# A change to a kernel

A Trainium2 kernel in raw Bass. Each change is traced through the code before it is run; then its result is given, and at the end why.

## The inputs

From the reference program:

~~~python
kernel_name = 'mk_seq_postln_d1_jaxref_r4_d4c86f'
_drawn_inputs = setup_inputs
def setup_inputs(seed: int=0):
    np.random.seed(seed)
    _w = jnp.asarray
    def _L0_attn_setup():
        import jax, jax.numpy as jnp
        import numpy as np
        B, T, D = (2, 512, 1024)
        H = 32
        HKV = 1
        HD = D // H
        key = jax.random.key(seed)
        ks = jax.random.split(key, 9)
        s = lambda fan_in: 1.0 / np.sqrt(fan_in)
        return {'x': jax.random.normal(ks[0], (B, T, D), dtype=jnp.float32), 'wq_w': jax.random.normal(ks[1], (H * HD, D), dtype=jnp.float32) * s(D), 'wq_b': jax.random.normal(ks[2], (H * HD,), dtype=jnp.float32) * 0.02, 'wk_w': jax.random.normal(ks[3], (HKV * HD, D), dtype=jnp.float32) * s(D), 'wk_b': jax.random.normal(ks[4], (HKV * HD,), dtype=jnp.float32) * 0.02, 'wv_w': jax.random.normal(ks[5], (HKV * HD, D), dtype=jnp.float32) * s(D), 'wv_b': jax.random.normal(ks[6], (HKV * HD,), dtype=jnp.float32) * 0.02, 'wo_w': jax.random.normal(ks[7], (D, H * HD), dtype=jnp.float32) * s(H * HD), 'wo_b': jax.random.normal(ks[8], (D,), dtype=jnp.float32) * 0.02}
    _L0_attn_in = _L0_attn_setup()
    def _L0_ffn_setup():
        import jax, jax.numpy as jnp
        import numpy as np
        FP8_MAX = 448.0
        EPS = 1e-12
        key = jax.random.key(seed)
        kx, kw = jax.random.split(key)
        x = jax.random.normal(kx, (8, 512, 1024), dtype=jnp.float32)
        weight = jax.random.normal(kw, (1024, 1024), dtype=jnp.float32) * 0.02
        return {'x': x, 'weight': weight}
    _L0_ffn_in = _L0_ffn_setup()
    _d = {'L0_attn_x': _L0_attn_in['x'], 'L0_attn_wq_w': _L0_attn_in['wq_w'], 'L0_attn_wq_b': _L0_attn_in['wq_b'], 'L0_attn_wk_w': _L0_attn_in['wk_w'], 'L0_attn_wk_b': _L0_attn_in['wk_b'], 'L0_attn_wv_w': _L0_attn_in['wv_w'], 'L0_attn_wv_b': _L0_attn_in['wv_b'], 'L0_attn_wo_w': _L0_attn_in['wo_w'], 'L0_attn_wo_b': _L0_attn_in['wo_b'], 'L0_ffn_weight': _L0_ffn_in['weight']}
    _x0 = _d['L0_attn_x']
    _d['L0_attn_x'] = jax.random.normal(jax.random.fold_in(jax.random.key(seed), 1), (2, 2048, 1024), dtype=_x0.dtype)
    del _x0
    return _d
def setup_inputs(seed=0):
    import zlib
    import numpy as np
    out = dict(_drawn_inputs(seed))
    spreads = {}
    factors = {'L0_attn_wq_b': 31.818, 'L0_attn_wk_b': 64.0, 'L0_attn_wo_b': 3.015}
    for name, (base, spread) in spreads.items():
        noise = np.random.default_rng([zlib.crc32(name.encode()), seed]).standard_normal(out[name].shape)
        drawn = base * np.exp(spread * noise) if base else spread * noise
        out[name] = jnp.asarray(drawn.astype(out[name].dtype))
    for name, factor in factors.items():
        out[name] = (out[name] * factor).astype(out[name].dtype)
    return out
~~~

## The kernel

This version passes the check below. Parts that the changes do not touch are left out, as marked.

~~~python
from contextlib import ExitStack
import concourse.bass as bass
from concourse import mybir
F32 = mybir.dt.float32
F32R = mybir.dt.float32r
BF16 = mybir.dt.bfloat16
I32 = mybir.dt.int32
ALU = mybir.AluOpType
ACT = mybir.ActivationFunctionType
AX = mybir.AxisListType
RMAX = bass.bass_isa.ReduceOp.max
P = 128
FP8_MAX = 448.0
SCALE_EPS = 1e-12
# ... lines 15 to 17 left out
def build(nc, x_t, x, w_qkv, b_qkv, w_o, b_o, w_f, out, B, T, H):
    D = x.shape[1]
    HD = D // H
    KT = D // P
    NB = 512
    TB = B * T // NB
    JB = T // NB
    QT = NB // P
    TT = T // P
    TILES = B * TT
    HG = P // HD
    G = H // HG
    MT = G + 1
    NH = D // 512
    SR = 3 * HD
    SM = SR + 2
    SCALE = float(HD) ** -0.5
    SAFE_NORMS = (EXP_SAFE / SCALE) ** 2
    SLOTS = QT
    REPS = HD // HG
# ... lines 38 to 49 stand in the diff
    ctx = ExitStack()
    def sem(name):
        return ctx.enter_context(nc.semaphore(name))
    with ctx:
        def sb(name, shape, dt=F32, stack=ctx):
            return stack.enter_context(nc.sbuf_tensor(name, shape, dt))
# ... lines 56 to 58 left out
        amax_x = sb("amax_x", [P, TILES])
        amax_w = sb("amax_w", [P, KT])
        small = sb("small", [P, 32])
        exponent = sb("exponent", [P, 1])
        flag = sb("flag", [P, 1], I32)
        with ExitStack() as s:
            w_hi = sb("w_hi", [P, MT, KT, P], F32R, s)
            w_lo = sb("w_lo", [P, MT, KT, P], F32R, s)
            xt_raw = sb("xt_raw", [P, KT, NB], F32, s)
            xt_hi = sb("xt_hi", [P, 2, KT, NB], F32R, s)
            xt_lo0 = sb("xt_lo0", [P, KT, NB], F32R, s)
            with ExitStack() as s_stage:
                w_stage = sb("w_stage", [P, 2, KT, P], F32, s_stage)
            xt_lo1 = sb("xt_lo1", [P, KT, NB], F32R, s)
            kv = sb("kv", [P, TB, NB], F32, s)
            bias = sb("bias", [P, MT], F32, s)
            head_sum = sb("head_sum", [P, P], F32R, s)
            raw = sb("raw", [P, 2, NB], F32, s)
            sq = sb("sq", [P, 2, NB], F32R, s)
            part_hi = sb("part_hi", [P, 2, NB], F32R, s)
            part_lo = sb("part_lo", [P, 2, NB], F32R, s)
            wf_tile = sb("wf_tile", [P, D], F32, s)
# ... lines 81 to 107 stand in the diff
                end_res = sb("end_res", [P, QT, D], F32, s_end)
                end_hi = sb("end_hi", [P, 2, KT, P], F32R, s_end)
                end_lo = sb("end_lo", [P, 2, KT, P], F32R, s_end)
            s.enter_context(nc.sbuf_tensor("prob_place", [P, SLOTS, HG, NB], F32))
# ... lines 112 to 125 stand in the diff
            xs_hi = sb("xs_hi", [P, 2, KT, P], F32R, s)
            xs_lo = sb("xs_lo", [P, 2, KT, P], F32R, s)
            y2 = sb("y2", [P, 2, D], F32, s)
            stats2 = sb("stats2", [P, 2, NH, 6], F32, s)
            moments2 = sb("moments2", [P, 2, 4], F32, s)
        bank = ctx.enter_context(nc.psum_tensor("bank", [P, 8, 512], F32))
# ... lines 132 to 142 left out
        qkv_done = sem("qkv_done")
        raw_ready = sem("raw_ready")
        sq_ready = sem("sq_ready")
        norm_done = sem("norm_done")
        norm_read = sem("norm_read")
# ... lines 148 to 154 stand in the diff
        v_turned = sem("v_turned")
        kv_sent = sem("kv_sent")
        bound_steps = sem("bound_steps")
        bound_all = sem("bound_all")
        flag_ready = sem("flag_ready")
# ... lines 160 to 168 left out
        wo_in = [sem("wo_in0"), sem("wo_in1")]
        wo_hi_cut, wo_cut = sem("wo_hi_cut"), sem("wo_cut")
# ... lines 171 to 179 left out
        den_done = sem("den_done")
# ... lines 181 to 186 left out
        y_done = sem("y_done")
        y_read = sem("y_read")
        res_in = sem("res_in")
        end_in = [sem(f"end_in{t}") for t in range(QT)]
        res_ready = sem("res_ready")
# ... lines 192 to 200 stand in the diff
        t_done = sem("t_done")
        t_hi = sem("t_hi")
        t_lo = sem("t_lo")
        f_done = sem("f_done")
        f_read = sem("f_read")
        ln2 = sem("ln2")
        y_sent = [sem("y_sent0"), sem("y_sent1")]
        SEQ_STEPS = G * QT * JB * (JB + 1) // 2
        SEQ_GROUPS = JB * G
        def key_tiles(j):
            return QT * (j + 1)
        def group(b, j, gp, r):
            return b * SEQ_GROUPS + (j * G + r) + gp * 2
        def step(b, j, gp, r):
            n = key_tiles(j)
            return b * SEQ_STEPS + (G * QT * j * (j + 1) // 2 + r * n) + gp * (2 * n)
        def projected(b, j, gp):
# ... lines 218 to 240 left out
        def one(ap):
            return ap.rearrange("p a n -> p (a n)")
# ... lines 243 to 246 left out
        def _(sp):
# ... lines 248 to 257 left out
            for m in range(1, MT):
                load_w(m)
            sp.dma_start(wf_tile[:], w_f[:, 0]).then_inc(wf_tile_in, 16)
            with sp.Fori(1, TB) as tb:
                for half in range(2):
                    k = slice(half * KT // 2, (half + 1) * KT // 2)
                    sp.wait_ge(xt_cut, tb * 2 + (half + 1))
                    sp.dma_start(xt_raw[:, k], x_t[bass.ds(tb, 1), :, k].rearrange("a p k n -> p (a k) n")).then_inc(xt_in, 16)
# ... lines 266 to 272 stand in the diff
                sp.dma_start(wo_stage[:, k % 2], w_o[:, k]).then_inc(wo_in[k % 2], 16)
            for s in part_sent:
                sp.wait_ge(s, 32 * (TB * G // 2 + 1))
            sp.wait_ge(kv_sent, 16 * (2 * B + TB))
            sp.wait_ge(zeros_sent, 32 * H * TB // P)
# ... lines 278 to 281 left out
            with sp.If(needed == 1):
                q_hi_m = q_hi_d.rearrange("t (h p) n -> h p t n", p=HD)
                q_lo_m = q_lo_d.rearrange("t (h p) n -> h p t n", p=HD)
                with sp.Fori(0, B) as b:
                    blocks = bass.ds(b * JB, JB)
                    sp.wait_ge(m_turned, b * H + 2)
                    sp.dma_start(k_m[:].bitcast(F32).rearrange("r (t n) -> r t n", n=NB), k_st_d[blocks].rearrange("t r n -> r t n")).then_inc(m_k_in, 16)
# ... lines 289 to 296 left out
                sp.wait_ge(m_sent, 32 * JB * (B * H + 1))
            sp.sem_inc(attend_go, 1)
            sp.dma_start(bo[:], b_o).then_inc(bo_in, 16)
# ... lines 300 to 302 left out
            def load_q(n, slot):
                heads = bass.ds(n * HG, HG)
                sp.dma_start(q_st[0:HD, slot].bitcast(F32), q_hi_h[heads].rearrange("h p n -> p h n")).then_inc(q_in, 16)
                sp.dma_start(q_st[HD:2 * HD, slot].bitcast(F32), q_lo_h[heads].rearrange("h p n -> p h n")).then_inc(q_in, 16)
                sp.dma_start(q_st[2 * HD:SR, slot].bitcast(F32), q_hi_h[heads].rearrange("h p n -> p h n")).then_inc(q_in, 16)
                sp.dma_start(q_st[SR:SM, slot].bitcast(F32), max_h[:, heads]).then_inc(q_in, 16)
                wait_apart(sp, q_in, n * 64 + 64)
            with sp.Fori(0, B) as b:
                sp.wait_ge(den_done, b * SEQ_GROUPS + 2)
                blocks = bass.ds(b * JB, JB)
                sp.dma_start(k_st[0:SR].bitcast(F32).rearrange("r (t n) -> r t n", n=NB), k_st_d[blocks].rearrange("t r n -> r t n")).then_inc(kv_in, 16)
# ... lines 314 to 319 stand in the diff
                        sp.wait_ge(ln1, tile * LN + LN)
                        sp.dma_start(res[:], x_tiles[bass.ds(tile, 1)].rearrange("a p d -> p (a d)")).then_inc(res_in, 16)
                    for r in range(2):
# ... lines 323 to 328 stand in the diff
                pairs_of_groups(sp, b, body)
                for t in range(QT):
                    tile = projected(b, JB, t)
                    if t == 0:
# ... lines 333 to 344 stand in the diff
            for i in range(2):
                sp.wait_ge(y_sent[i], 16 * (TILES // 2 + 1))
        @block.gpsimd
        def _(pool):
# ... lines 349 to 364 left out
            def inverse_deviation(moments, done, before):
                wait_apart(pool, done, before + (NH + 1))
                nc.gpsimd.tensor_scalar(moments[:, 1:2], moments[:, 1:2], LN_EPS, None, ALU.add).then_inc(done, 1)
                wait_apart(pool, done, before + (NH + 2))
                nc.gpsimd.tensor_tensor(moments[:, 2:3], moments[:, 1:2], exponent[:], ALU.pow).then_inc(done, 1)
            with pool.Fori(0, TB // 2) as i:
                for r in range(2):
                    tb = i * 2 + r
                    wait_apart(pool, qkv_done, tb * MT + MT)
                    if r == 1:
                        pool.wait_ge(w_cut, MT)
                    for half in range(2):
# ... lines 377 to 381 left out
                        nc.gpsimd.tensor_tensor(xt_lo[r][:, k], xt_raw[:, k], xt_hi[:, r, k].bitcast(F32), ALU.subtract).then_inc(xt_cut, 1)
            for k in range(KT):
                pool.wait_ge(wo_hi_cut, k + 1)
                nc.gpsimd.tensor_tensor(wo_lo[:, k], wo_stage[:, k % 2], wo_hi[:, k].bitcast(F32), ALU.subtract).then_inc(wo_cut, 1)
            pool.wait_ge(bound_steps, 4)
            nc.gpsimd.partition_all_reduce(small[:, 3:6], small[:, 0:3], P, RMAX).then_inc(bound_all, 1)
            pool.wait_ge(attend_go, 1)
            nc.gpsimd.memset(k_st[SR:SM].bitcast(F32), -1.0).then_inc(fixed, 1)
# ... lines 390 to 395 left out
            nc.gpsimd.affine_select(out=spread[:].rearrange("p c (h d) -> p (c h) d", d=HD), in_=spread[:].rearrange("p c (h d) -> p (c h) d", d=HD),
                                    compare_op=ALU.not_equal, fill=1.0, base=0, pattern=[[-REPS, QT * HG], [0, HD]], channel_multiplier=1).then_inc(fixed, 1)
            pool.wait_ge(fixed, FIXED)
            pool.wait_ge(bo_in, 16)
            with pool.Fori(0, B) as b:
                def body(j, gp, first, last):
                    if j > 0:
                        tile = projected(b, j, gp)
                        pool.wait_ge(res_in, stored_alone(b, j, gp) * 16 + 16)
                        nc.gpsimd.tensor_tensor(res[:], res[:], bo[:], ALU.add).then_inc(res_ready, 1)
                        wait_apart(pool, att_hi_cut, tile + 1)
                        heads = att[:, (j - 1) % 2 * G:(j - 1) % 2 * G + G, bass.ds(gp * P, P)]
                        nc.gpsimd.tensor_tensor(att_lo[:], heads, att_hi[:].bitcast(F32), ALU.subtract).then_inc(att_cut, 1)
# ... lines 409 to 417 left out
                    if j > 0:
                        inverse_deviation(moments[:, 0], ln1, tile * LN + LN)
                pairs_of_groups(pool, b, body)
                for t in range(QT):
                    tile = projected(b, JB, t)
                    pool.wait_ge(att_hi_cut, tile + 1)
                    heads = att[:, (JB - 1) % 2 * G:(JB - 1) % 2 * G + G, t * P:(t + 1) * P]
                    nc.gpsimd.tensor_tensor(end_lo[:, t % 2], heads, end_hi[:, t % 2].bitcast(F32), ALU.subtract).then_inc(att_cut, 1)
                    pool.wait_ge(end_in[t], b * 16 + 16)
                    nc.gpsimd.tensor_tensor(end_res[:, t], end_res[:, t], bo[:], ALU.add).then_inc(res_ready, 1)
                    if t >= 1:
                        inverse_deviation(moments[:, (t - 1) % 2], ln1, (tile - 1) * LN + LN)
# ... lines 430 to 436 stand in the diff
                wait_apart(pool, t_done, n + 1)
# ... lines 438 to 444 stand in the diff
                    clip(i, r + 2)
                    inverse_deviation(moments2[:, r % 2], ln2, (i * 4 + r) * LN2)
            i = TILES // 4 - 1
            for r in range(4):
                if r < 2:
                    clip(i, r + 2)
                inverse_deviation(moments2[:, r % 2], ln2, (i * 4 + r) * LN2)
        @block.scalar
        def _(act):
            act.sem_inc(raw_ready, 2)
            act.sem_inc(sq_ready, 2)
            act.sem_inc(p_done, 2)
            act.sem_inc(pv_moved, 2)
# ... lines 458 to 464 stand in the diff
                for i in range(TB * H // P):
                    act.dma_start(max_d[c].rearrange("t h n -> (t h) n")[i * P:(i + 1) * P], zeros[:]).then_inc(zeros_sent, 16)
            act.wait_ge(b_in, 16)
            def send(tb, m):
                act.wait_ge(lo_cut, tb * G + (m + 3))
                rows = slice(m * P, (m + 1) * P)
                act.dma_start(q_hi_d[bass.ds(tb, 1), rows].rearrange("a p n -> p (a n)"), part_hi[:, m % 2].bitcast(F32)).then_inc(part_sent[m % 2], 16)
                act.dma_start(q_lo_d[bass.ds(tb, 1), rows].rearrange("a p n -> p (a n)"), part_lo[:, m % 2].bitcast(F32)).then_inc(part_sent[m % 2], 16)
            with act.Fori(0, TB) as tb:
                for m in range(MT):
                    act.wait_ge(qkv_done, tb * MT + (m + 1 + 2 * MT))
                    if m == G:
                        nc.scalar.activation(one(kv[:, bass.ds(tb, 1)]), bank[:, KV_BANK], ACT.Identity, bias=bias[:, m:m + 1]).then_inc(raw_ready, 1)
                    else:
                        u = tb * G + m
                        act.wait_ge(lo_cut, u + 1)
                        nc.scalar.activation(raw[:, m % 2], bank[:, m % 2], ACT.Identity, bias=bias[:, m:m + 1]).then_inc(raw_ready, 1)
                        act.wait_ge(norm_done, u + 1)
# ... lines 483 to 505 stand in the diff
                act.sem_inc(m_sent, 32 * JB)
                with act.Fori(0, B) as b:
                    with act.Fori(0, H) as h:
                        act.wait_ge(m_lo_cut, b * H + h + 2)
                        for c, part in ((0, max_hi), (1, max_lo)):
                            for j in range(JB):
                                act.dma_start(max_d[c].rearrange("t h (q p) -> (t h) q p", p=P)[bass.ds(b * (JB * H) + j * H + h, 1)].rearrange("a q p -> (a q) p"),
                                              part[j * QT:(j + 1) * QT].bitcast(F32)).then_inc(m_sent, 16)
            with act.Fori(0, B) as b:
                act.wait_ge(end_sent, b * (16 * QT) + 16 * QT)
                act.wait_ge(ln1, b * (TT * LN) + LN)
                def body(j, gp, first, last):
                    for r in range(2):
                        s0 = step(b, j, gp, r)
                        for t in range(key_tiles(j)):
# ... lines 521 to 527 left out
                            if t == 1 and not (first and r == 0):
                                act.wait_ge(pv_done, s0 + SLOTS)
                                nc.scalar.activation(group_before(j, gp, r), bank[:, 4 + (1 - r)], ACT.Copy).then_inc(pv_moved, 1)
                            if j > 0 and r == 0 and t == key_tiles(j) // 2 - 1:
                                act.wait_ge(att_ready, b * SEQ_GROUPS + (j * G + 2))
                                act.wait_ge(y_done, projected(b, j, gp) * 2 + 4)
                                heads = att[:, (j - 1) % 2 * G:(j - 1) % 2 * G + G, bass.ds(gp * P, P)]
                                nc.scalar.activation(att_hi[:], heads, ACT.Copy).then_inc(att_hi_cut, 1)
                pairs_of_groups(act, b, body)
                act.wait_ge(pv_done, (b + 1) * SEQ_STEPS + SLOTS)
                nc.scalar.activation(att[:, (JB - 1) % 2 * G + G - 1], bank[:, 5], ACT.Copy).then_inc(pv_moved, 1)
                def end_store(t):
                    tile = projected(b, JB, t)
                    act.wait_ge(ln1, tile * LN + (LN + 6))
                    act.dma_start(x1_d[bass.ds(tile, 1)].rearrange("a p d -> p (a d)"), end_res[:, t]).then_inc(end_sent, 16)
                for t in range(QT):
                    act.wait_ge(att_ready, b * SEQ_GROUPS + (SEQ_GROUPS + 2))
                    act.wait_ge(y_done, projected(b, JB, t) * 2 + 2)
                    heads = att[:, (JB - 1) % 2 * G:(JB - 1) % 2 * G + G, t * P:(t + 1) * P]
                    nc.scalar.activation(end_hi[:, t % 2], heads, ACT.Copy).then_inc(att_hi_cut, 1)
                    if t >= 2:
# ... lines 549 to 556 stand in the diff
                act.wait_ge(f_done, n + 1)
                nc.scalar.activation(xs_hi[:, r % 2].rearrange("p k n -> p (k n)"),
                                     bank[:, 2 * (r % 2):2 * (r % 2) + 2].rearrange("p k n -> p (k n)"), ACT.Copy).then_inc(t_hi, 1)
            def store(r, n):
                act.wait_ge(ln2, n * LN2 + 6)
                act.dma_start(out_tiles[bass.ds(n, 1)].rearrange("a p d -> p (a d)"), y2[:, r % 2]).then_inc(y_sent[r % 2], 16)
            upper(0, 0)
            with act.Fori(0, TILES // 4 - 1) as i:
# ... lines 565 to 567 left out
            i = TILES // 4 - 1
# ... lines 569 to 573 left out
        def _(dve):
# ... lines 575 to 579 left out
            def normalise(z, moments, done, before):
                dve.wait_ge(done, before + (NH + 3))
                nc.vector.tensor_scalar(z, z, moments[:, 0:1], moments[:, 2:3], ALU.subtract, ALU.mult).then_inc(done, 1)
# ... lines 583 to 588 left out
            dve.sem_inc(ln1, LN)
            dve.sem_inc(t_lo, 2)
            dve.sem_inc(f_read, 4)
            for m in range(MT):
# ... lines 593 to 595 left out
                nc.vector.tensor_tensor(w_lo[:, m], w_stage[:, m % 2], w_hi[:, m].bitcast(F32), ALU.subtract).then_inc(w_cut, 1)
            def norm(tb, m):
                dve.wait_ge(norm_done, tb * G + (m + 3))
                nc.vector.reduce_max(norms[:, bass.ds(tb, 1), m:m + 1].rearrange("p a b -> p (a b)"), bank[:, 2 + m % 2], AX.X).then_inc(norm_read, 1)
            with dve.Fori(0, TB) as tb:
                for m in range(G):
                    u = tb * G + m
                    dve.wait_ge(raw_ready, tb * MT + (m + 3))
                    dve.wait_ge(part_sent[m % 2], tb * (16 * G) + 32 * (m // 2 + 1))
                    nc.vector.tensor_copy(part_hi[:, m % 2], raw[:, m % 2]).then_inc(hi_cut, 1)
                    dve.wait_ge(hi_cut, u + 1)
                    nc.vector.tensor_tensor(part_lo[:, m % 2], raw[:, m % 2], part_hi[:, m % 2].bitcast(F32), ALU.subtract).then_inc(lo_cut, 1)
                    if m >= 1:
                        norm(tb, m - 1)
                    if m == 1:
# ... lines 611 to 630 stand in the diff
            dve.wait_ge(norm_read, TB * G + 2)
            dve.wait_ge(k_norm_read, TB)
            dve.wait_ge(wf_tile_read, KT + 1)
            nc.vector.memset(small[:, 0:3], 0.0).then_inc(bound_steps, 1)
            dve.wait_ge(bound_steps, 1)
            nc.vector.tensor_reduce(small[:, 0:1], norms[:, :, 0:G], AX.XY, ALU.max).then_inc(bound_steps, 1)
            nc.vector.tensor_reduce(small[0:HD, 1:2], one(norms[0:HD, :, G:MT]), AX.X, ALU.max).then_inc(bound_steps, 1)
            nc.vector.tensor_reduce(small[:, 2:3], amax_w[:], AX.X, ALU.max).then_inc(bound_steps, 1)
            dve.wait_ge(bound_all, 1)
# ... lines 640 to 645 stand in the diff
                dve.sem_inc(m_s_read, 2)
                dve.sem_inc(m_lo_cut, 1)
                dve.wait_ge(project_over, 1)
                with dve.Fori(0, B) as b:
                    with dve.Fori(0, H) as h:
                        n = b * H + h
                        for q in range(TT):
                            scores = bank[:, 4 * (q % 2):4 * (q % 2) + 4].rearrange("p a n -> p (a n)")[:, 0:(q + 1) * P]
                            dve.wait_ge(m_s_done, n * TT + (q + 1))
                            nc.vector.reduce_max(row_max[:, q:q + 1], scores, AX.X).then_inc(m_s_read, 1)
                        dve.wait_ge(m_turned, n + 3)
                        dve.wait_ge(m_sent, n * (32 * JB) + 32 * JB)
                        nc.vector.tensor_copy(max_hi[:], bank[0:TT, 0, 0:P]).then_inc(m_hi_cut, 1)
                        dve.wait_ge(m_hi_cut, n + 1)
                        nc.vector.tensor_tensor(max_lo[:], bank[0:TT, 0, 0:P], max_hi[:].bitcast(F32), ALU.subtract).then_inc(m_lo_cut, 1)
            def invert(n):
                dve.wait_ge(den_done, n + 3)
                nc.vector.reciprocal(r_den[:], bank[:, DEN_BANK, 0:P]).then_inc(den_read, 1)
            def normalise_group(n, slot):
                dve.wait_ge(spread_done, n + 1)
                dve.wait_ge(pv_moved, n + 3)
                nc.vector.tensor_tensor(slot, slot, bank[:, DEN_BANK], ALU.mult).then_inc(att_ready, 1)
            def add_residual(z, tile, half, y_bank):
                cols = slice(half * 512, (half + 1) * 512)
                dve.wait_ge(y_done, tile * 2 + (half + 5))
                dve.wait_ge(res_ready, tile + 1)
                nc.vector.tensor_tensor(z[:, cols], bank[:, y_bank], z[:, cols], ALU.add).then_inc(y_read, 1)
            def largest(z, tile):
                dve.wait_ge(ln1, tile * LN + (LN + 6))
                nc.vector.tensor_reduce(amax_x[:, bass.ds(tile, 1)], z, AX.X, ALU.max, apply_absolute_value=True).then_inc(ln1, 1)
            with dve.Fori(0, B) as b:
                def body(j, gp, first, last):
                    for r in range(2):
                        n, s0 = group(b, j, gp, r), step(b, j, gp, r)
                        NT = key_tiles(j)
                        dve.wait_ge(den_done, n + 1)
                        for t in range(NT):
                            off = first_query(j, t)
                            if t >= 1:
                                dve.wait_ge(p_done, s0 * 2 + (2 * t + 4))
                                if t >= QT * j:
                                    dve.wait_ge(masked, n * QT + (t - QT * j + 1))
                                new = prob[:, t % SLOTS, :, off:NB]
                                if t == 1:
                                    if off > 0:
                                        nc.vector.tensor_copy(acc[:, r, :, 0:off], prob[:, 0, :, 0:off])
                                    nc.vector.tensor_tensor(acc[:, r, :, off:NB], prob[:, 0, :, off:NB], new, ALU.add).then_inc(acc_done, 2)
                                else:
                                    dve.wait_ge(acc_done, s0 + (t + SLOTS))
                                    nc.vector.tensor_tensor(acc[:, r, :, off:NB], acc[:, r, :, off:NB], new, ALU.add).then_inc(acc_done, 1)
                            if t == 2 and not (first and r == 0):
# ... lines 697 to 702 stand in the diff
                                    add_residual(res[:], tile, 0, Y_BANK)
                                if r == 1 and t == min(NT // 2 + 3, NT - 1):
                                    add_residual(res[:], tile, 1, Y_BANK)
                                    dve.wait_ge(y_read, tile * 2 + 4)
                                    moments_of(res[:], stats[:, 0], moments[:, 0], ln1, tile * LN + LN)
                                if r == 1 and t == NT - 1:
                                    normalise(res[:], moments[:, 0], ln1, tile * LN + LN)
                                    largest(res[:], tile)
                pairs_of_groups(dve, b, body)
                invert(b * SEQ_GROUPS + (SEQ_GROUPS - 1))
                normalise_group(b * SEQ_GROUPS + (SEQ_GROUPS - 1), att[:, (JB - 1) % 2 * G + G - 1])
                def end_normalise(t):
                    tile = projected(b, JB, t)
                    normalise(end_res[:, t], moments[:, t % 2], ln1, tile * LN + LN)
                    largest(end_res[:, t], tile)
                for t in range(QT):
                    tile = projected(b, JB, t)
                    for half in range(2):
                        add_residual(end_res[:, t], tile, half, Y_BANK - half)
                    dve.wait_ge(y_read, tile * 2 + 4)
                    if t >= 1:
                        end_normalise(t - 1)
                    moments_of(end_res[:, t], stats[:, t % 2], moments[:, t % 2], ln1, tile * LN + LN)
# ... lines 726 to 753 stand in the diff
                nc.vector.tensor_tensor(xs_lo[:, r % 2].rearrange("p k n -> p (k n)"),
                                        bank[:, 2 * (r % 2):2 * (r % 2) + 2].rearrange("p k n -> p (k n)"),
                                        xs_hi[:, r % 2].rearrange("p k n -> p (k n)").bitcast(F32), ALU.subtract).then_inc(t_lo, 1)
            def finish(i, r, n):
                s = r % 2
                z = y2[:, s]
                dve.wait_ge(f_done, n + 3)
                dve.wait_ge(y_sent[s], i * 32 + 16 * (r // 2 + 1))
                nc.vector.scalar_tensor_tensor(out=z, in0=bank[:, 4 + 2 * s:4 + 2 * s + NH].rearrange("p a n -> p (a n)"), scalar=small[:, 19:20],
                                               in1=x1[:, r], op0=ALU.mult, op1=ALU.add).then_inc(f_read, 1)
# ... lines 764 to 770 stand in the diff
                    finish(i, r, i * 4 + r)
            i = TILES // 4 - 1
            for r in range(4):
                if r < 3:
# ... lines 775 to 777 left out
        def _(pe):
            THREE = ((0, 0), (1, 0), (0, 1))
            pe.sem_inc(qkv_done, 2 * MT)
            pe.sem_inc(norm_done, 2)
            pe.sem_inc(s_done, 1)
            pe.sem_inc(pv_done, SLOTS)
            pe.sem_inc(den_done, 2)
            pe.sem_inc(y_done, 4)
# ... lines 786 to 788 left out
            def norm(tb, m):
                pe.wait_ge(sq_ready, tb * G + (m + 3))
                pe.wait_ge(norm_read, tb * G + (m + 1))
                nc.tensor.matmul(bank[:, 2 + m % 2], head_sum[:], sq[:, m % 2], start=True, stop=True).then_inc(norm_done, 1)
            with pe.Fori(0, TB // 2) as i:
                for r in range(2):
                    tb = i * 2 + r
                    for m in range(MT):
                        pe.wait_ge(w_cut, m + 1)
                        if m < G:
                            pe.wait_ge(sq_ready, tb * G + (m + 1))
                        else:
                            pe.wait_ge(raw_ready, tb * MT + 2)
# ... lines 802 to 808 left out
                        last.then_inc(qkv_done, 1)
                        if m >= 1:
                            norm(tb, m - 1)
            pe.wait_ge(raw_ready, TB * MT + 2)
            pe.wait_ge(sq_ready, TB * G + 2)
# ... lines 814 to 818 left out
            pe.wait_ge(norm_read, TB * G + 2)
            for tb in range(TB):
# ... lines 821 to 823 left out
                nc.tensor.matmul(bank[:, 2 + tb % 2], head_sum[0:HD, :], sq[0:HD, tb % 2], start=True, stop=True).then_inc(k_norm_done, 1)
            pe.wait_ge(flag_ready, 1)
            needed = pe.value_load(flag[0:1, 0:1], min_val=0, max_val=1)
            with pe.If(needed == 1):
                pe.sem_inc(m_turned, 2)
                with pe.Fori(0, B) as b:
                    wait_apart(pe, m_k_in, b * 16 + 16)
                    with pe.Fori(0, H // 2) as hp:
                        for r in range(2):
# ... lines 833 to 848 left out
                            nc.tensor.transpose(bank[0:TT, 0, 0:P], row_max[:], ident[:]).then_inc(m_turned, 1)
            pe.wait_ge(fixed, FIXED)
            def half_projection(hi, lo, half, y_bank, part, parts):
# ... lines 852 to 857 left out
                if part == parts - 1:
                    last.then_inc(y_done, 1)
            with pe.Fori(0, B) as b:
# ... lines 861 to 867 left out
                def denominators(n, r):
# ... lines 869 to 873 left out
                    last.then_inc(den_done, 1)
# ... lines 875 to 880 left out
                pe.wait_ge(q_in, b * (SEQ_GROUPS * 64) + 64)
                scores(b * SEQ_STEPS, 0, 0, 0)
                def body(j, gp, first, last_pair):
                    NT = key_tiles(j)
                    for r in range(2):
                        n, s0 = group(b, j, gp, r), step(b, j, gp, r)
                        for t in range(NT):
# ... lines 888 to 896 left out
                            if t >= QT * j:
                                pe.wait_ge(masked, n * QT + (t - QT * j + 1))
# ... lines 899 to 917 left out
                for t in range(QT):
                    tile = projected(b, JB, t)
                    pe.wait_ge(att_cut, tile + 1)
                    for half in range(2):
                        if t == 0 and half == 0:
                            pe.wait_ge(y_read, tile * 2 + 2)
                            pe.wait_ge(att_ready, b * SEQ_GROUPS + (SEQ_GROUPS + 2))
# ... lines 925 to 927 left out
            def turn(r, n):
                pe.wait_ge(sim_ready, n * 2 + 2)
# ... lines 930 to 933 left out
            def product(r, n):
                pe.wait_ge(t_lo, n + 3)
                pe.wait_ge(f_read, n + 3)
                for h in range(NH):
                    cols = slice(h * 512, (h + 1) * 512)
                    for k in range(KT):
                        pe.wait_ge(wf_cut, k + 1)
# ... lines 941 to 944 left out
            pe.wait_ge(y_read, 2 * TILES + 2)
# ... lines 946 to 957 left out
def kernel(L0_attn_x, L0_attn_wq_w, L0_attn_wq_b, L0_attn_wk_w, L0_attn_wk_b, L0_attn_wv_w, L0_attn_wv_b,
# ... lines 959 to 963 left out
    B, T, D = x.shape
# ... lines 965 to 986 left out
~~~

## The check

Each version is built for the chip and then run in the instruction-level simulator with its race detector on. The run must end, and the outputs must be finite and agree with the reference within bounds. A version can fail by a data race, a semaphore race, a deadlock, NaN or inf, wrong values, a read of memory that it has not written, or a refusal by the build. The simulator fills memory that was never written with NaN and refuses most reads of bytes that still belong to an earlier tile.

## Change 1, to the kernel above

~~~diff
--- before.py
+++ after.py
@@ -38,12 +38,14 @@
     FIXED = 4 + HG
     LN = 7
     LN2 = 6
+    assert KT == B * G // 2
     assert HG == 4 and NH == 2 and TB == KT and G == 2 * QT and JB % 2 == 0 and TILES % 4 == 0
     q_hi_d = nc.dram_tensor("q_hi_d", (TB, H * HD, NB), F32).ap()
     q_lo_d = nc.dram_tensor("q_lo_d", (TB, H * HD, NB), F32).ap()
     k_st_d = nc.dram_tensor("k_st_d", (TB, SR, NB), F32).ap()
     v_d = nc.dram_tensor("v_d", (TB, P, QT, HD), F32).ap()
     max_d = nc.dram_tensor("max_d", (2, TB, H, NB), F32).ap()
+    wf_sim_d = nc.dram_tensor("wf_sim_d", (P, KT, D), F32).ap()
     x1_d = nc.dram_tensor("x1_d", (TILES, P, D), F32).ap()
     x_tiles = x.rearrange("(n p) d -> n p d", p=P)
     out_tiles = out.rearrange("(n p) d -> n p d", p=P)
@@ -81,27 +83,28 @@
             v_t = sb("v_t", [P, TB, QT, HD], F32, s)
             norms = sb("norms", [P, TB, MT], F32, s)
             centre = sb("centre", [P, B], F32, s)
+            centre_part = sb("centre_part", [P, TB], F32, s)
             zeros = sb("zeros", [P, NB], F32, s)
+            wo_stage = sb("wo_stage", [P, 2, D], F32, s)
             xt_lo = (xt_lo0, xt_lo1)
             k_hi = xt_hi[:, :, 0:JB]
             k_lo = [lo[:, 0:JB] for lo in xt_lo]
         with ExitStack() as s:
             wo_hi = sb("wo_hi", [P, KT, D], F32R, s)
+            bo = sb("bo", [P, D], F32, s)
             wo_lo = sb("wo_lo", [P, KT, D], F32R, s)
-            with ExitStack() as s_stage:
-                wo_stage = sb("wo_stage", [P, 2, D], F32, s_stage)
+            res = sb("res", [P, D], F32, s)
             with ExitStack() as s_maxima:
                 q_m = sb("q_m", [SR, 2, T], F32R, s_maxima)
                 k_m = sb("k_m", [SR, T], F32R, s_maxima)
                 row_max = sb("row_max", [P, TT], F32, s_maxima)
                 max_hi = sb("max_hi", [TT, P], F32R, s_maxima)
                 max_lo = sb("max_lo", [TT, P], F32R, s_maxima)
-            bo = sb("bo", [P, D], F32, s)
-            res = sb("res", [P, D], F32, s)
             k_st = sb("k_st", [SM, T], F32R, s)
             v_sb = sb("v_sb", [P, TT, HD], F32, s)
             q_st = sb("q_st", [SM, 2, HG, NB], F32R, s)
             acc = sb("acc", [P, 2, HG, NB], F32, s)
+            att = sb("att", [P, 2 * G, NB], F32, s)
             with ExitStack() as s_prob:
                 prob = sb("prob", [P, SLOTS, HG, NB], F32, s_prob)
             with ExitStack() as s_end:
@@ -112,14 +115,16 @@
             head_col = sb("head_col", [P, HG, HD], F32, s)
             spread = sb("spread", [P, QT, P], F32, s)
             r_den = sb("r_den", [P, P], F32, s)
-            att = sb("att", [P, 2 * G, NB], F32, s)
+            wf_piece = sb("wf_piece", [P, D], F32, s)
             att_hi = sb("att_hi", [P, KT, P], F32R, s)
             att_lo = sb("att_lo", [P, KT, P], F32R, s)
             stats = sb("stats", [P, 2, NH, 6], F32, s)
             moments = sb("moments", [P, 2, 4], F32, s)
         with ExitStack() as s:
             wf_hi = sb("wf_hi", [P, KT, D], F32R, s)
+            s.enter_context(nc.sbuf_tensor("bo_place", [P, D], F32))
             wf_lo = sb("wf_lo", [P, KT, D], F32R, s)
+            s.enter_context(nc.sbuf_tensor("res_place", [P, D], F32))
             wf = sb("wf", [P, KT, D], F32, s)
             x1 = sb("x1", [P, 4, D], F32, s)
             x_sim = sb("x_sim", [P, 2, D], F32, s)
@@ -148,7 +153,10 @@
         hi_cut = sem("hi_cut")
         lo_cut = sem("lo_cut")
         part_sent = [sem("part_sent0"), sem("part_sent1")]
-        k_steps = sem("k_steps")
+        k_summed = sem("k_summed")
+        centred = sem("centred")
+        k_cut = sem("k_cut")
+        v_copied = sem("v_copied")
         k_sq = sem("k_sq")
         k_norm_done = sem("k_norm_done")
         k_norm_read = sem("k_norm_read")
@@ -192,9 +200,12 @@
         ln1 = sem("ln1")
         x1_sent = sem("x1_sent")
         end_sent = sem("end_sent")
+        piece_in = sem("piece_in")
+        piece_clip = sem("piece_clip")
+        piece_sent = sem("piece_sent")
         wf_in = [sem(f"wf_in{k}") for k in range(KT)]
         scale_steps = sem("scale_steps")
-        wf_clip, wf_hi_cut, wf_cut = sem("wf_clip"), sem("wf_hi_cut"), sem("wf_cut")
+        wf_hi_cut, wf_cut = sem("wf_hi_cut"), sem("wf_cut")
         g_all = sem("g_all")
         x1_in = [sem(f"x1_in{i}") for i in range(4)]
         sim_ready = sem("sim_ready")
@@ -266,7 +277,6 @@
                     wait_apart(sp, xt_in, tb * 32 + 16 * (half + 1))
                 sp.wait_ge(wf_tile_read, tb + 1)
                 sp.dma_start(wf_tile[:], one(w_f[:, bass.ds(tb, 1)])).then_inc(wf_tile_in, 16)
-            sp.wait_ge(qkv_done, (TB + 2) * MT)
             for k in range(KT):
                 if k >= 2:
                     sp.wait_ge(wo_cut, k - 1)
@@ -314,6 +324,10 @@
                 sp.dma_start(v_sb[:].rearrange("p (t q) d -> p t (q d)", q=QT), v_d[blocks].rearrange("t p q d -> p t (q d)")).then_inc(kv_in, 16)
                 load_q(b * SEQ_GROUPS, 0)
                 def body(j, gp, first, last):
+                    if j == 0:
+                        piece = b * (G // 2) + gp
+                        sp.wait_ge(piece_sent, piece * 16 + 16)
+                        sp.dma_start(wf_piece[:], one(w_f[:, bass.ds(piece, 1)])).then_inc(piece_in, 16)
                     if j > 0:
                         tile = projected(b, j, gp)
                         sp.wait_ge(x1_sent, stored_alone(b, j, gp) * 16 + 16)
@@ -323,6 +337,9 @@
                         if not (last and r == 1):
                             sp.wait_ge(s_done, step(b, j, gp, r) * 2 + 1)
                             load_q(group(b, j, gp, r) + 1, 1 - r)
+                    if j == 0:
+                        sp.wait_ge(piece_clip, piece * 2 + 2)
+                        sp.dma_start(one(wf_sim_d[:, bass.ds(piece, 1)]), wf_piece[:]).then_inc(piece_sent, 16)
                     if j > 0:
                         sp.wait_ge(ln1, tile * LN + (LN + 6))
                         sp.dma_start(x1_d[bass.ds(tile, 1)].rearrange("a p d -> p (a d)"), res[:]).then_inc(x1_sent, 16)
@@ -333,12 +350,15 @@
                         sp.wait_ge(pv_done, (b + 1) * SEQ_STEPS + SLOTS)
                         sp.wait_ge(acc_done, (b + 1) * SEQ_STEPS + SLOTS)
                     sp.dma_start(end_res[:, t], x_tiles[bass.ds(tile, 1)].rearrange("a p d -> p (a d)")).then_inc(end_in[t], 16)
+            sp.wait_ge(den_done, B * SEQ_GROUPS + 2)
+            sp.wait_ge(piece_sent, 16 * (KT + 1))
+            for k in range(KT):
+                sp.dma_start(wf[:, k], wf_sim_d[:, k]).then_inc(wf_in[k], 16)
+            sp.wait_ge(x1_sent, 16 * (TILES - B * QT + 1))
+            for r in range(4):
+                sp.dma_start(x1[:, r], x1_d[r]).then_inc(x1_in[r], 16)
             sp.wait_ge(end_sent, 16 * QT * (B + 1))
-            sp.wait_ge(x1_sent, 16 * (TILES - B * QT + 1))
-            sp.wait_ge(ln1, LN * (TILES + 1))
-            for k in range(KT):
-                sp.dma_start(wf[:, k], w_f[:, k]).then_inc(wf_in[k], 16)
-            with sp.Fori(0, TILES // 4) as i:
+            with sp.Fori(1, TILES // 4) as i:
                 for r in range(4):
                     sp.wait_ge(f_read, i * 4 + r + 1)
                     sp.dma_start(x1[:, r], x1_d[bass.ds(i * 4 + r, 1)].rearrange("a p d -> p (a d)")).then_inc(x1_in[r], 16)
@@ -430,7 +450,8 @@
                 inverse_deviation(moments[:, (QT - 1) % 2], ln1, projected(b, JB, QT - 1) * LN + LN)
             pool.wait_ge(scale_steps, 1)
             nc.gpsimd.partition_all_reduce(small[:, 9:10], small[:, 8:9], P, RMAX).then_inc(g_all, 1)
-            pool.wait_ge(scale_steps, 5)
+            pool.wait_ge(scale_steps, 4)
+            pool.wait_ge(sim_ready, 2)
             def clip(i, r):
                 n = i * 4 + r
                 pool.wait_ge(x1_in[r % 4], i * 16 + 16 * (r // 4 + 1))
@@ -438,7 +459,6 @@
                 nc.gpsimd.tensor_scalar(x_sim[:, r % 2], x1[:, r % 4], small[:, 14:15], FP8_MAX, ALU.mult, ALU.min).then_inc(sim_ready, 1)
                 wait_apart(pool, sim_ready, n * 2 + 1)
                 nc.gpsimd.tensor_scalar(x_sim[:, r % 2], x_sim[:, r % 2], -FP8_MAX, None, ALU.max).then_inc(sim_ready, 1)
-            clip(0, 0)
             clip(0, 1)
             with pool.Fori(0, TILES // 4 - 1) as i:
                 for r in range(4):
@@ -458,7 +478,7 @@
             for s in part_sent:
                 act.sem_inc(s, 32)
             act.sem_inc(end_sent, 16 * QT)
-            for s in (x1_sent, *y_sent):
+            for s in (x1_sent, piece_sent, *y_sent):
                 act.sem_inc(s, 16)
             act.wait_ge(consts, 5)
             for c in range(2):
@@ -483,23 +503,22 @@
                         nc.scalar.activation(sq[:, m % 2], bank[:, m % 2], ACT.Square, bias=bias[:, m:m + 1]).then_inc(sq_ready, 1)
                     if m >= 1:
                         send(tb, m - 1)
+            act.wait_ge(norm_done, TB * G + 2)
             for tb in range(TB):
-                b = tb // JB
-                act.wait_ge(k_steps, 5 * b + 3)
-                act.wait_ge(norm_done, TB * G + 2)
+                act.wait_ge(wo_in[tb % 2], 16 * (tb // 2 + 1))
+                act.wait_ge(qkv_done, (TB + 2) * MT)
+                nc.scalar.activation(wo_hi[:, tb], wo_stage[:, tb % 2], ACT.Copy).then_inc(wo_hi_cut, 1)
+                act.wait_ge(centred, tb // JB + 1)
                 if tb >= 2:
                     act.wait_ge(k_norm_done, tb - 1)
                 nc.scalar.activation(sq[0:HD, tb % 2], kv[0:HD, tb], ACT.Square).then_inc(k_sq, 1)
-            act.wait_ge(k_steps, 5 * B + 1)
+            act.wait_ge(v_copied, 1)
             act.dma_start(v_d.rearrange("t p q d -> p t (q d)"), v_t[:].rearrange("p t q d -> p t (q d)")).then_inc(kv_sent, 16 * TB)
             for b in range(B):
-                act.wait_ge(k_steps, 5 * (b + 1))
+                act.wait_ge(k_cut, 2 * (b + 1))
                 blocks = slice(b * JB, (b + 1) * JB)
                 act.dma_start(k_st_d[blocks, 0:2 * HD].rearrange("t r n -> r t n"), k_hi[0:2 * HD, b].bitcast(F32)).then_inc(kv_sent, 16)
                 act.dma_start(k_st_d[blocks, 2 * HD:SR].rearrange("t r n -> r t n"), k_lo[b][2 * HD:SR].bitcast(F32)).then_inc(kv_sent, 16)
-            for k in range(KT):
-                act.wait_ge(wo_in[k % 2], 16 * (k // 2 + 1))
-                nc.scalar.activation(wo_hi[:, k], wo_stage[:, k % 2], ACT.Copy).then_inc(wo_hi_cut, 1)
             act.wait_ge(flag_ready, 1)
             needed = act.value_load(flag[0:1, 0:1], min_val=0, max_val=1)
             with act.If(needed == 1):
@@ -549,8 +568,9 @@
                         end_store(t - 2)
                 end_store(QT - 2)
                 end_store(QT - 1)
+            act.wait_ge(y_done, 2 * TILES + 4)
             for k in range(KT):
-                act.wait_ge(wf_clip, 2 * k + 2)
+                act.wait_ge(wf_in[k], 16)
                 nc.scalar.activation(wf_hi[:, k], wf[:, k], ACT.Copy).then_inc(wf_hi_cut, 1)
             def upper(r, n):
                 act.wait_ge(t_done, n + 3)
@@ -611,20 +631,24 @@
                         dve.wait_ge(wf_tile_in, tb * 16 + 16)
                         nc.vector.tensor_reduce(amax_w[:, bass.ds(tb, 1)], wf_tile[:], AX.X, ALU.max, apply_absolute_value=True).then_inc(wf_tile_read, 1)
                 norm(tb, G - 1)
-            dve.wait_ge(raw_ready, TB * MT + 2)
+                dve.wait_ge(raw_ready, tb * MT + (MT + 2))
+                nc.vector.reduce_sum(centre_part[0:SR, bass.ds(tb, 1)], one(kv[0:SR, bass.ds(tb, 1)]), AX.X).then_inc(k_summed, 1)
             for b in range(B):
                 keys = kv[0:SR, b * JB:(b + 1) * JB]
-                nc.vector.tensor_reduce(centre[0:SR, b:b + 1], keys, AX.XY, ALU.add).then_inc(k_steps, 1)
-                dve.wait_ge(k_steps, 5 * b + 1)
-                nc.vector.tensor_scalar(centre[0:SR, b:b + 1], centre[0:SR, b:b + 1], 1.0 / T, None, ALU.mult).then_inc(k_steps, 1)
-                dve.wait_ge(k_steps, 5 * b + 2)
-                nc.vector.tensor_scalar(keys, keys, centre[0:SR, b:b + 1], None, ALU.subtract).then_inc(k_steps, 1)
-                dve.wait_ge(k_steps, 5 * b + 3)
-                nc.vector.tensor_copy(k_hi[0:SR, b], keys).then_inc(k_steps, 1)
-                dve.wait_ge(k_steps, 5 * b + 4)
-                nc.vector.tensor_tensor(k_lo[b][0:SR], keys, k_hi[0:SR, b].bitcast(F32), ALU.subtract).then_inc(k_steps, 1)
+                dve.wait_ge(k_summed, TB + 2 * b)
+                nc.vector.reduce_sum(centre[0:SR, b:b + 1], centre_part[0:SR, b * JB:(b + 1) * JB], AX.X).then_inc(k_summed, 1)
+                dve.wait_ge(k_summed, TB + 2 * b + 1)
+                nc.vector.tensor_scalar(centre[0:SR, b:b + 1], centre[0:SR, b:b + 1], 1.0 / T, None, ALU.mult).then_inc(k_summed, 1)
+                dve.wait_ge(k_summed, TB + 2 * b + 2)
+                nc.vector.tensor_scalar(keys, keys, centre[0:SR, b:b + 1], None, ALU.subtract).then_inc(centred, 1)
             dve.wait_ge(v_turned, 1)
-            nc.vector.tensor_copy(v_t[:].rearrange("p t q d -> p (t q d)"), bank[:, 0:2].rearrange("p a n -> p (a n)")).then_inc(k_steps, 1)
+            nc.vector.tensor_copy(v_t[:].rearrange("p t q d -> p (t q d)"), bank[:, 0:2].rearrange("p a n -> p (a n)")).then_inc(v_copied, 1)
+            for b in range(B):
+                keys = kv[0:SR, b * JB:(b + 1) * JB]
+                dve.wait_ge(centred, b + 1)
+                nc.vector.tensor_copy(k_hi[0:SR, b], keys).then_inc(k_cut, 1)
+                dve.wait_ge(k_cut, 2 * b + 1)
+                nc.vector.tensor_tensor(k_lo[b][0:SR], keys, k_hi[0:SR, b].bitcast(F32), ALU.subtract).then_inc(k_cut, 1)
             for tb in range(TB):
                 dve.wait_ge(k_norm_done, tb + 1)
                 nc.vector.reduce_max(norms[:, tb, G:MT], bank[:, 2 + tb % 2], AX.X).then_inc(k_norm_read, 1)
@@ -640,6 +664,11 @@
             nc.vector.tensor_tensor(small[:, 6:7], small[:, 3:4], small[:, 4:5], ALU.mult).then_inc(bound_steps, 1)
             dve.wait_ge(bound_steps, 5)
             nc.vector.tensor_scalar(flag[:], small[:, 6:7], SAFE_NORMS, None, ALU.is_gt).then_inc(flag_ready, 1)
+            nc.vector.tensor_scalar(small[:, 13:14], small[:, 5:6], SCALE_EPS, None, ALU.max).then_inc(bound_steps, 1)
+            dve.wait_ge(bound_steps, 6)
+            nc.vector.reciprocal(small[:, 17:18], small[:, 13:14]).then_inc(bound_steps, 1)
+            dve.wait_ge(bound_steps, 7)
+            nc.vector.tensor_scalar(small[:, 15:16], small[:, 17:18], FP8_MAX, None, ALU.mult).then_inc(bound_steps, 1)
             dve.wait_ge(flag_ready, 1)
             needed = dve.value_load(flag[0:1, 0:1], min_val=0, max_val=1)
             with dve.If(needed == 1):
@@ -697,6 +726,12 @@
                                 invert(n - 1)
                             if t == 3 and not (first and r == 0):
                                 normalise_group(n - 1, group_before(j, gp, r))
+                            if j == 0 and r == 1 and t == 2:
+                                piece = b * (G // 2) + gp
+                                dve.wait_ge(piece_in, piece * 16 + 16)
+                                nc.vector.tensor_scalar(wf_piece[:], wf_piece[:], small[:, 15:16], FP8_MAX, ALU.mult, ALU.min).then_inc(piece_clip, 1)
+                                dve.wait_ge(piece_clip, piece * 2 + 1)
+                                nc.vector.tensor_scalar(wf_piece[:], wf_piece[:], -FP8_MAX, None, ALU.max).then_inc(piece_clip, 1)
                             if j > 0:
                                 tile = projected(b, j, gp)
                                 if r == 1 and t == 1:
@@ -726,28 +761,23 @@
                 end_normalise(QT - 1)
             dve.wait_ge(ln1, LN * (TILES + 1))
             nc.vector.tensor_reduce(small[:, 8:9], amax_x[:], AX.X, ALU.max).then_inc(scale_steps, 1)
-            nc.vector.tensor_copy(small[:, 10:11], small[:, 5:6]).then_inc(scale_steps, 1)
             dve.wait_ge(g_all, 1)
+            nc.vector.tensor_scalar(small[:, 12:13], small[:, 9:10], SCALE_EPS, None, ALU.max).then_inc(scale_steps, 1)
             dve.wait_ge(scale_steps, 2)
-            nc.vector.tensor_scalar(small[:, 12:14], small[:, 9:11], SCALE_EPS, None, ALU.max).then_inc(scale_steps, 1)
+            nc.vector.reciprocal(small[:, 16:17], small[:, 12:13]).then_inc(scale_steps, 1)
             dve.wait_ge(scale_steps, 3)
-            nc.vector.reciprocal(small[:, 16:18], small[:, 12:14]).then_inc(scale_steps, 1)
+            nc.vector.tensor_scalar(small[:, 14:15], small[:, 16:17], FP8_MAX, None, ALU.mult).then_inc(scale_steps, 1)
             dve.wait_ge(scale_steps, 4)
-            nc.vector.tensor_scalar(small[:, 14:16], small[:, 16:18], FP8_MAX, None, ALU.mult).then_inc(scale_steps, 1)
+            dve.wait_ge(x1_in[0], 16)
+            nc.vector.tensor_scalar(x_sim[:, 0], x1[:, 0], small[:, 14:15], FP8_MAX, ALU.mult, ALU.min).then_inc(sim_ready, 1)
+            dve.wait_ge(sim_ready, 1)
+            nc.vector.tensor_scalar(x_sim[:, 0], x_sim[:, 0], -FP8_MAX, None, ALU.max).then_inc(sim_ready, 1)
+            nc.vector.tensor_tensor(small[:, 18:19], small[:, 14:15], small[:, 15:16], ALU.mult).then_inc(scale_steps, 1)
             dve.wait_ge(scale_steps, 5)
-            nc.vector.tensor_tensor(small[:, 18:19], small[:, 14:15], small[:, 15:16], ALU.mult).then_inc(scale_steps, 1)
-            dve.wait_ge(scale_steps, 6)
             nc.vector.reciprocal(small[:, 19:20], small[:, 18:19]).then_inc(scale_steps, 1)
-            for k in range(KT):
-                dve.wait_ge(wf_in[k], 16)
-                nc.vector.tensor_scalar(wf[:, k], wf[:, k], small[:, 15:16], FP8_MAX, ALU.mult, ALU.min).then_inc(wf_clip, 1)
-                dve.wait_ge(wf_clip, 2 * k + 1)
-                nc.vector.tensor_scalar(wf[:, k], wf[:, k], -FP8_MAX, None, ALU.max).then_inc(wf_clip, 1)
-                if k >= 1:
-                    dve.wait_ge(wf_hi_cut, k)
-                    nc.vector.tensor_tensor(wf_lo[:, k - 1], wf[:, k - 1], wf_hi[:, k - 1].bitcast(F32), ALU.subtract).then_inc(wf_cut, 1)
-            dve.wait_ge(wf_hi_cut, KT)
-            nc.vector.tensor_tensor(wf_lo[:, KT - 1], wf[:, KT - 1], wf_hi[:, KT - 1].bitcast(F32), ALU.subtract).then_inc(wf_cut, 1)
+            def lower_wf(k):
+                dve.wait_ge(wf_hi_cut, k + 1)
+                nc.vector.tensor_tensor(wf_lo[:, k], wf[:, k], wf_hi[:, k].bitcast(F32), ALU.subtract).then_inc(wf_cut, 1)
             def lower(r, n):
                 dve.wait_ge(t_hi, n + 1)
                 dve.wait_ge(f_done, n + 1)
@@ -764,7 +794,12 @@
                 dve.wait_ge(f_read, n + 5)
                 moments_of(z, stats2[:, s], moments2[:, s], ln2, n * LN2)
                 normalise(z, moments2[:, s], ln2, n * LN2)
+            for k in range(KT // 2):
+                lower_wf(k)
             lower(0, 0)
+            for k in range(KT // 2, KT):
+                lower_wf(k)
+            dve.wait_ge(end_sent, 16 * QT * (B + 1))
             with dve.Fori(0, TILES // 4 - 1) as i:
                 for r in range(4):
                     lower(r + 1, i * 4 + r + 1)
~~~

### Trace

1. Hunks in order.
- An assert KT == B*G//2, and DRAM `wf_sim_d`.
- SBUF: `centre_part` and `wo_stage` join stage one. `bo`, `res` and `att` move, `wf_piece` is new, and `bo_place`/`res_place` are holes in stage three.
- Semaphores: `k_steps` and `wf_clip` go; `k_summed`, `centred`, `k_cut`, `v_copied` and `piece_*` come.
- SP: loses the `qkv_done` wait before the `wo` loads, streams eight `w_f` pieces, and loads `wf` and the first four `x1` earlier.
- Pool: waits `scale_steps` 4 and `sim_ready` 2, and loses `clip(0, 0)`.
- Act: interleaves the `wo_hi` cuts with the `k_sq` squares, and `wf_hi` waits `y_done` and `wf_in`.
- DVE: per-block key sums, the weight scale early, piece clips, `clip(0, 0)`, and `lower_wf`.

2. Numbers: KT=8, TB=8, JB=4, QT=4, G=8, MT=9, SR=96, TILES=32, SEQ_GROUPS=32. B*G//2 = 8, so the assert holds.

3. Space, stage one in bytes.
- w_hi 36864, w_lo 36864, xt_raw 16384, xt_hi 32768 and xt_lo0 16384 reach 139264. xt_lo1 (over w_stage) reaches 155648 and kv 172032.
- bias 36 and head_sum 512 reach 172580. Six buffers of 4096 reach 197156. norms 288, centre 8, centre_part 32 and zeros 2048 reach 199532. wo_stage 8192 gives 207724.
- The visible base is 296, so 208020 of the about 212992 usable. That leaves 4972 for lines 56 to 58, which are left out, and any padding. Three small constants fit; this cannot be closed fully.

4. Stage two offsets: wo_hi 0, bo 32768, wo_lo 36864, res 69632, k_st 73728, v_sb 81920, q_st 83968, acc 100352, att 116736, prob 149504 to 182272, wf_piece 185344, end 197760. `wo_stage` (199532 on) meets none of it. Stage three: wf_hi 0, wf_lo 36864, wf 73728, x1 106496, x_sim 122880, xs_hi 131072, xs_lo 139264, y2 147456.

5. Can `wo_hi` land on `w_hi` while the projection still reads it? Act waits `qkv_done, (TB + 2) * MT` = 90, which is 18 initial plus 72. Pool's `wo_lo` over `w_lo` follows `wo_hi_cut`. SP's reloads wait `wo_cut`, so both readers of `wo_stage[k % 2]` are finished.

6. Does the interleaved act loop hang? Trip 0 needs `wo_in[0]` 16 and `centred` 1. Trip 2 needs `wo_in[0]` 32, hence `wo_cut` 1 from pool, whose cut loop depends on act only through `wo_hi_cut` 1. Trip 7 needs `k_norm_done` 6. PE's norms need `k_sq` and presumably DVE's `k_norm_read`, which DVE reaches after `v_turned` and `k_cut`. DVE needs nothing from act's later trips, so no cycle appears in the printed lines.

7. Key sums. In trip tb, DVE waits `raw_ready` tb*9+11, the count after act's ninth write of that block; at tb=7 it is 74, the final value. That write does not need DVE's next trip. `k_summed` reaches 8; b=0 waits 8, 9, 10, and b=1 waits 10, 11, 12. Each step waits for the one before. The mean is the sum of four block sums over 2048, the same quantity as before.

8. `k_hi`/`k_lo` lie on `xt_hi`/`xt_lo`. DVE has seen `raw_ready` 74, behind the last `qkv_done`, so those matmuls are over. Act sends after `k_cut` 2 and 4 and `v_copied` 1. SP's total for `kv_sent` is 128 + 64 = 192 = 16*12, unchanged.

9. Weight scale: column 13 from column 5 after `bound_all`, then 17, then 15, with waits 6 and 7. The last increment makes 8, and nobody waits 8. Is column 15 read stale by the piece clip? The Trainium skill warns that the drain alone does not make a same-engine read safe, and that an intervening DVE op removes the hazard. Before the first clip (j=0, r=1, t=2) DVE waits `acc_done, s0 + (t + SLOTS)`, an increment by later DVE instructions. That completion follows column 15 on the in-order queue. `amax_w` is complete through `wf_tile_read` KT+1.

10. Piece traffic. Piece 0: `piece_sent` 16 comes from act's initial increment; load; DVE waits `piece_in` 16, clips, waits `piece_clip` 1, clips again; SP waits 2 and stores. Piece 3 waits 64, piece 4 (b=1, gp=0) 80, piece 7 128. The final wait is 16*9 = 144. Each load follows the previous store's completion, so the buffer is not overwritten early. `wf_piece` lies on `part_lo` and `wf_tile`, both retired before (`part_sent`; the `wf_tile` reads precede `k_cut`).

11. Does SP stalling on `piece_clip` starve q? In body gp it first loads groups (gp,1) and (gp+1,0), then waits. DVE's t=2 of (gp,1) needs no q later than that group's, and that q is in. So it moves on.

12. Early `wf` load over k_st, v_sb, q_st and part of acc. SP waits `den_done` 66, the last denominators, the last readers of `acc`. It had waited `pv_done` and `acc_done` for each b before the `end_res` loads, which covers `v_sb` and the scores. `wf_sim_d` is read after `piece_sent` 144, full completion.

13. Early `x1` load covers 106496 to 122880, so acc's tail and `att[0:3]`. Could j=2's heads still be read? The wait `x1_sent` 16*25 follows all 24 tiles stored in bodies, each behind `att_hi_cut`, `att_cut` and the product. The end tiles use `att[8:16]`, from 133120 on, clear of `x1`. Tiles 0 to 3 appear to be j=1 tiles of b=0 and so already in `x1_d`; the formula in `projected` is left out.

14. `x_sim`, `xs_hi` and `xs_lo` lie on att and are written after DVE's wait of `ln1` 7*33, past every head read. `y2` and `stats2` lie on `end_res`, which act's DMAs may still read. DVE's `dve.wait_ge(end_sent, 16 * QT * (B + 1))` = 192 stands before the loop with `finish`.

15. `wf_hi` over `wo_hi`: act waits `y_done` 68 = 4 + 64, all projections. `wf_lo` over `wo_lo` follows `wf_hi_cut`. `bo_place` keeps the second pair aligned.

16. `sim_ready`: DVE makes 1 and 2, waiting 1 between. Pool starts only after 2, then 3 and 4 for tile 1, so no count has two possible sources. Column 14 is published by `scale_steps` 4, and column 18 by 5. Column 19 is read in `finish`, after `f_done`, which follows later `wf_cut` increments.

17. Tail order: `lower(0, 0)` needs `t_hi` 1, which act gives after all eight `wf_hi` cuts. Those need no `wf_cut`. PE's product needs `wf_cut` k+1, given before and after. SP's loop from i=1 waits `f_read` 5 first: 4 initial plus `finish` 0. No cycle.

18. Weighing. No fault was found in the printed lines. The riskiest new access is `x1` loaded over `att` and `acc`, closed by `x1_sent` 16*25 and `den_done` 66. One open point is the stage-one total, with under 5 KiB left for three unseen lines. The forecast is a pass.

Verdict before the run: it passes the check (chance of passing: 82 in 100).

### Result

The version passed the check.

## Why change 1 passed

A near version failed with a data race:

~~~text
RaceCondition: Single-core race (core 0)
WRITE(y2) without proper synchronization with prior op READ(end_res) that updates end_sent to 144, but this WRITE only waited on end_sent >= 128. The prior op is SDMA packets on HWDGE queue of Activation (qActDynamicHW) engines 0,1,2,3,4,5,6,7,8,9,10,11,12,13,14,15 (#141 on engine 0).
[cut]
~~~

From that version to this one:

~~~diff
--- before.py
+++ after.py
@@ -800,4 +800,5 @@
             for k in range(KT // 2, KT):
                 lower_wf(k)
+            dve.wait_ge(end_sent, 16 * QT * (B + 1))
             with dve.Fori(0, TILES // 4 - 1) as i:
                 for r in range(4):
~~~

The tightest spot is `y2` over `end_res`. Counting from the stage start, `y2` covers 147456 to 155648. The change moves `att` before `prob`, so `end_res` starts at 149504, and the two holes of stage three push `y2` up to 147456. `finish(0, 0, 0)` writes `y2[:, 0]`, whose second half lies on `end_res[:, 0]`, which act's `end_store` sends from.

Before the change SP waited `end_sent` 192 ahead of every `x1` load, so whatever depended on `x1_in` came after the stores. Now `x1` tiles 0 to 3 load before SP's wait, and that chain is gone. The added `dve.wait_ge(end_sent, 16 * QT * (B + 1))` restores it: 64 initial plus 2 × 64 is 192.

The near version lacks only this line. Its message names WRITE(y2) against the READ(end_res) that brings `end_sent` to 144: 64 + 64 + 16, the first store of b=1. The write was ordered only behind 128, likely inherited from act's `end_sent` wait at b=1, which asks for 128. The `ln1` wait covers the computation on `end_res`, not the DMA reading it.

The deciding rule comes from the message and, in the Trainium skill's DMA page, from the statement that only the full completion increment shows a transfer done.

On a chip. No chip run of this version is shown, and a pass in the simulator leaves that open.

The trace in hindsight. The forecast was right. Step 14 decided it: it named `y2` on `end_res`, act's DMAs still reading, and the 192 wait that the near version lacks. Step 18 ranked `x1` over `att` and `acc` as riskiest; the near run points to step 14's pair instead.



The pass settles step 3's doubt about unseen lines 56 to 58: stage one was built. Step 13's reading of tiles 0 to 3 rested on the left-out `projected`, and step 6 on left-out PE lines ("presumably"); the pass agrees with both.

To carry over. When loads are hoisted above a wait on store completions and buffers are moved, list every later writer that was ordered only through those loads, and check that each still waits for the full count of the DMA reading the bytes it overwrites.
